# A change to a kernel

A Trainium2 kernel in raw Bass. Each change is traced through the code before it is run; then its result is given, and at the end why.

## The inputs

From the reference program:

~~~python
kernel_name = 'mk_decoder_preln_d4_seqx_r4_55d34e'
~~~

The reference program's inputs, by name, type and shape:

~~~text
x: float32 [8, 100, 256]
ctx_1024: float32 [8, 361, 256]
ctxb_2048x8: float32 [8, 361, 8]
mask_Bx1x1xS2_if1: int32 [8, 1, 1, 361]
mask_BxSxS2_bk0: bool [8, 100, 361]
L0_attn_w_q: float32 [16, 64, 256]
L0_attn_w_k: float32 [16, 64, 256]
L0_attn_w_v: float32 [16, 64, 256]
L0_attn_w_o: float32 [1024, 256]
L0_xattn_Wq: float32 [256, 256]
L0_xattn_bq: float32 [256]
L0_xattn_Wk: float32 [256, 256]
L0_xattn_bk: float32 [256]
L0_xattn_Wv: float32 [256, 256]
L0_xattn_bv: float32 [256]
L0_xattn_Wo: float32 [256, 256]
L0_xattn_bo: float32 [256]
L0_ffn_Ws1: float32 [256, 128]
L0_ffn_Ws2: float32 [128, 256]
L0_ffn_W1: float32 [8, 256, 128]
L0_ffn_W2: float32 [8, 128, 256]
L0_ffn_Wr: float32 [256, 8]
L1_attn_Wq: float32 [256, 256]
L1_attn_bq: float32 [256]
L1_attn_Wk: float32 [256, 256]
L1_attn_bk: float32 [256]
L1_attn_Wv: float32 [256, 256]
L1_attn_bv: float32 [256]
L1_attn_Wo: float32 [256, 256]
L1_attn_bo: float32 [256]
L1_xattn_Wq: float32 [256, 256]
L1_xattn_bq: float32 [256]
L1_xattn_Wk: float32 [256, 256]
L1_xattn_bk: float32 [256]
L1_xattn_Wv: float32 [256, 256]
L1_xattn_bv: float32 [256]
L1_xattn_Wo: float32 [256, 256]
L1_xattn_bo: float32 [256]
L1_ffn_gate_w: float32 [256, 8]
L1_ffn_gate_b: float32 [8]
L1_ffn_w1: float32 [8, 256, 1024]
L1_ffn_b1: float32 [8, 1024]
L1_ffn_w2: float32 [8, 1024, 256]
L1_ffn_b2: float32 [8, 256]
L1_ffn_ws1: float32 [256, 1024]
L1_ffn_bs1: float32 [1024]
L1_ffn_ws2: float32 [1024, 256]
L1_ffn_bs2: float32 [256]
L2_attn_delta: float32 [256, 2, 1]
L2_attn_alpha: float32 [256, 2, 1]
L2_attn_beta: float32 [256, 2, 1]
L2_attn_gamma: float32 [256, 2]
L2_attn_omega: float32 [256]
L2_xattn_Wq: float32 [256, 256]
L2_xattn_Wkv: float32 [512, 256]
L2_xattn_Wout: float32 [256, 256]
L2_ffn_Wr: float32 [8, 256]
L2_ffn_W1: float32 [8, 256, 1024]
L2_ffn_W2: float32 [8, 1024, 256]
L3_attn_q_c: float32 [64, 256]
L3_attn_beta: float32 [16]
L3_attn_Wq: float32 [256, 256]
L3_attn_bq: float32 [256]
L3_attn_Wk: float32 [256, 256]
L3_attn_bk: float32 [256]
L3_attn_Wv: float32 [256, 256]
L3_attn_bv: float32 [256]
L3_attn_Wo: float32 [256, 256]
L3_attn_bo: float32 [256]
L3_xattn_Wq: float32 [256, 256]
L3_xattn_Wk: float32 [256, 256]
L3_xattn_Wv: float32 [256, 256]
L3_xattn_Wo: float32 [256, 256]
L3_xattn_bo: float32 [256]
L3_ffn_Wg: float32 [256, 256]
L3_ffn_bg: float32 [256]
L3_ffn_We: float32 [8, 256, 256]
L3_ffn_be: float32 [8, 256]
~~~

## The kernel

This version passes the check below. Parts that the changes do not touch are left out, as marked.

~~~python
from contextlib import ExitStack
import numpy as np
import concourse.bass as bass
from concourse import mybir
B, S, E = 8, 100, 256
P = 128
KC = E // P
SKV = 361
CH = 121
NCH = 3
PADKV = CH * NCH
LAST = SKV - CH * (NCH - 1)
# ... lines 13 to 22 left out
class Net:
    def __init__(self, nc, ctx, dram):
        self.nc, self.ctx, self.dram = nc, ctx, dram
        self.x = ctx.enter_context(nc.sbuf_tensor("x", [S, B, E], F32))
        self.ident = ctx.enter_context(nc.sbuf_tensor("ident", [P, P], F32))
# ... lines 28 to 31 left out
        self.wide = ctx.enter_context(nc.psum_tensor("wide", [P, 4, 512], F32))
        self.turned = ctx.enter_context(nc.psum_tensor("turned", [P, 2, 512], F32))
        self.summed = ctx.enter_context(nc.psum_tensor("summed", [P, 2, 512], F32))
# ... lines 35 to 106 left out
def l0_attn(net):
    nc, dram = net.nc, net.dram
    H, D, G = 16, 64, 4
    HD = H * D
    MC = HD // P
    PER = MC // 2
    NG = H // G
# ... lines 114 to 131 left out
    with ExitStack() as ctx:
        def sb(name, shape, dt=F32):
            return ctx.enter_context(nc.sbuf_tensor("l0a_" + name, shape, dt))
        wq, wk, wv = (sb(n, [P, KC, HD]) for n in ("wq", "wk", "wv"))
        wo = sb("wo", [P, MC, E])
        causal = sb("causal", [S, S])
        pairs = [(wq[:], dram["l0a_wq"]), (wk[:], dram["l0a_wk"]), (wv[:], dram["l0a_wv"]),
                 (wo[:], dram["l0a_wo"]), (causal[:], dram["causal"])]
# ... lines 140 to 143 left out
        v1 = sb("v1", [S, 2, H, D + 1])
# ... lines 145 to 148 left out
        rs = sb("rs", [S, H])
        y = sb("y", [S, 2, H, D])
        yt = sb("yt", [P, MC, S])
        sem = {n: net.sem("l0a_" + n) for n in (
            "loaded", "var_ready", "std_ready", "xn_ready", "side_psum", "side_done0", "side_done1",
            "s_psum", "s_ready", "p_ready", "pt_psum", "pt_ready", "y_psum", "y_ready")}
        side_done = (sem["side_done0"], sem["side_done1"])
        scored, side, turned, summed = net.wide[:, 0:2, :], net.wide[:, 2:4, :], net.turned, net.summed
# ... lines 157 to 175 left out
        with nc.Block() as block:
# ... lines 177 to 180 left out
            def _(pe):
# ... lines 182 to 205 left out
                            pe.wait_ge(sem["y_ready"], (b + 1) * NG)
# ... lines 207 to 224 left out
                def weigh(b, n, g, slot):
                    if g == 0:
                        wait_read(pe, "v0", b)
                        wait_read(pe, "v1", b)
                    pe.wait_ge(sem["pt_ready"], n + 1)
                    if not isinstance(n, int) or n >= 2:
                        pe.wait_ge(sem["y_ready"], n - 1)
                    for j in range(G):
                        last = pe.matmul(summed[0:S, g % 2, j * (D + 1):(j + 1) * (D + 1)], pt[:, g % 2, j, :],
                                         v1[:, slot, first_head(g) + 2 * j, :], start=True, stop=True)
                    last.then_inc(sem["y_psum"], 1)
                def step(b, slot, g):
# ... lines 237 to 267 left out
            def _(act):
# ... lines 269 to 285 left out
                        act.wait_ge(sem["y_psum"], n - 1)
                    act.activation(pt[:, g % 2], turned[0:S, g % 2, 0:G * S].rearrange("s (j t) -> s j t", j=G), ACT.Copy).then_inc(sem["pt_ready"], 1)
                def step(b, slot, g):
# ... lines 289 to 309 left out
            def _(dve):
# ... lines 311 to 322 left out
                def shift(n, g):
# ... lines 324 to 326 left out
                    one = sc[:, g % 2]
# ... lines 328 to 334 left out
                def divide(n, g, slot):
                    dve.wait_ge(sem["y_psum"], n + 1)
                    got = summed[0:S, g % 2, 0:G * (D + 1)].rearrange("s (j d) -> s j d", j=G)
                    dve.reciprocal(rs[:, g * G:(g + 1) * G].unsqueeze(2), got[:, :, D:D + 1])
                    dve.drain()
                    dve.tensor_tensor(y[:, slot, first_head(g):first_head(g) + 2 * G - 1:2, :], got[:, :, 0:D],
                                      rs[:, g * G:(g + 1) * G].unsqueeze(2).broadcast_to([S, G, D]), ALU.mult).then_inc(sem["y_ready"], 1)
                def step(b, slot, g):
                    n = b * NG + g
                    if has("xt", b) and g == 0:
                        normalise(dve, net, xn[:], b + 1).then_inc(sem["xn_ready"], 1)
                    shift(n, g)
                    for place in range(3):
                        for what in TIMETABLE[g][place]:
                            if has(what, b) and what in BY_VECTOR:
                                piece(what, b + 1 if what in FRONT else b - 1, 1 - slot)
                        if place == 1 and (not isinstance(n, int) or n >= 2):
                            divide(n - 2, (g - 2) % NG, slot if g >= 2 else 1 - slot)
# ... lines 353 to 366 left out
def cross_attn(net, name, H, rope=False, biases=False, mask=None, gate=False):
    nc, dram = net.nc, net.dram
    D = E // H
    HP = P // D
# ... lines 371 to 375 left out
    V = 32 if upright else D + 1
# ... lines 377 to 381 left out
    with ExitStack() as ctx:
        def sb(n, shape, dt=F32):
            return ctx.enter_context(nc.sbuf_tensor(name + "_" + n, shape, dt))
        w = {n: sb(n, [P, KC, E]) for n in ("wq", "wk", "wv", "wo")}
        pairs = [(w[n][:], dram[name + "_" + n]) for n in w]
        headmask = sb("headmask", [P, HP])
        pairs.append((headmask[:], dram[f"headmask{D}"]))
        bo = None
# ... lines 390 to 393 left out
        if name + "_bo" in dram:
            bo = sb("bo", [P, E])
# ... lines 396 to 408 left out
        if mask:
            words = sb("words", [S, 2, dram[mask[0]].shape[-1]], I32)
            bias = sb("bias", [S, 2, SKV])
# ... lines 412 to 416 left out
        qm = sb("qm", [P, 2, KC, HP, S])
        kt = sb("kt", [P, 2, KC, PADKV])
        v1 = sb("v1", [CH, 2, NCH, H, V])
# ... lines 420 to 422 left out
        rs = sb("rs", [S, H])
        y = sb("y", [S, H, D])
        if upright:
            sums = sb("sums", [P, H // 4, S])
        yt = sb("yt", [P, KC, S])
        delta = sb("delta", [S, E])
        mark = sb("mark", [1, 1])
        sem = {n: net.sem(name + "_" + n) for n in (
            "loaded", "ctx0", "ctx1", "mask_used", "var_ready", "std_ready", "cleared", "gate_sum", "gate_ready", "xn_ready",
            "side_psum", "side_done", "front_ready", "s_psum", "m_ready", "p_ready", "pt_psum", "pt_even", "pt_odd",
            "y_psum", "y_ready", "q_ready", "qm_ready")}
        side, summed = net.summed[:, 1, :], net.summed[:, 0, :]
        wide, turned = net.wide, net.turned
# ... lines 436 to 449 left out
                engine.wait_ge(sem["y_psum"], g - 1)
# ... lines 451 to 467 left out
        with nc.Block() as block:
# ... lines 469 to 487 left out
            def _(pe):
# ... lines 489 to 523 left out
                        pe.wait_ge(sem["y_ready"], b + 1)
# ... lines 525 to 528 left out
                            pe.wait_ge(sem["y_ready"], b + 1)
# ... lines 530 to 546 left out
                def weigh(b, g, h, slot):
                    pe.wait_ge(pt_ready[h % 2], b * (H // 2) + h // 2 + 1)
                    if h == 0 and (not isinstance(b, int) or b >= 1):
                        pe.wait_ge(sem["y_ready"], b)
                    for c in range(NCH):
                        if upright:
                            last = pe.matmul(summed[(h % 4) * V:(h % 4 + 1) * V, (h // 4) * S:(h // 4 + 1) * S], v1[:, slot, c, h, :],
                                             pt[:, h % 4, c, :], start=c == 0, stop=c == NCH - 1)
                        else:
                            last = pe.matmul(summed[0:S, h * V:(h + 1) * V], pt[:, h % 4, c, :], v1[:, slot, c, h, :],
                                             start=c == 0, stop=c == NCH - 1)
                    last.then_inc(sem["y_psum"], 1)
                def step(b, slot, i):
# ... lines 560 to 562 left out
                        pe.wait_ge(sem["qm_ready"], b + 1)
# ... lines 564 to 593 left out
            def _(act):
# ... lines 595 to 617 left out
                def take(b):
                    act.wait_ge(sem["y_psum"], (b + 1) * H)
                    act.activation(sums[:], summed[:, 0:H // 4 * S].rearrange("p (a s) -> p a s", s=S), ACT.Copy).then_inc(sem["y_ready"], 1)
                def step(b, slot, i):
# ... lines 622 to 640 left out
            def _(pool):
                def by_head(b, slot, first):
                    pool.wait_ge(sem["q_ready"], b + 1)
                    for m in range(KC):
                        last = pool.tensor_tensor(qm[:, slot, m], qt[:, m, :].unsqueeze(1).broadcast_to([P, HP, S]),
                                                  headmask[:].unsqueeze(2).broadcast_to([P, HP, S]), ALU.mult)
                    last.then_inc(sem["qm_ready"], 1)
# ... lines 648 to 655 left out
            def _(dve):
# ... lines 657 to 670 left out
                def piece(what, n, b, slot):
# ... lines 672 to 703 left out
                    elif what in ("v0", "v1"):
                        dve.wait_ge(sem["side_psum"], n + 1)
                        for c in (0, 1) if what == "v0" else (2,):
                            rows = CH if c < NCH - 1 else LAST
                            got = side[0:rows, (c % 2) * E:(c % 2 + 1) * E].rearrange("s (h d) -> s h d", h=H)
# ... lines 709 to 738 left out
                def divide(bank):
                    got = bank.rearrange("s (h d) -> s h d", h=H)
                    dve.reciprocal(rs[:].unsqueeze(2), got[:, :, D:D + 1])
                    dve.drain()
                    return dve.tensor_tensor(y[:], got[:, :, 0:D], rs[:].unsqueeze(2).broadcast_to([S, H, D]), ALU.mult)
                def divide_batch(b):
                    dve.wait_ge(sem["y_psum"], (b + 1) * H)
                    divide(summed[0:S, 0:H * V]).then_inc(sem["y_ready"], 1)
                def step(b, slot, i):
# ... lines 748 to 778 left out
def cross_attn16(net, name, rope=False, biases=False, key_mask=False, gate=False, load=False):
    nc, dram = net.nc, net.dram
    H, D, V, Q = 16, 16, 32, 4
    NQ = H // Q
    QUADS = B * NQ
    SCALE = D ** -0.5
    R = 32
# ... lines 786 to 791 left out
    with ExitStack() as ctx:
        def sb(n, shape, dt=F32):
            return ctx.enter_context(nc.sbuf_tensor(name + "_" + n, shape, dt))
# ... lines 795 to 797 left out
        keys_pairs, values_pairs, pairs = [(w["wk"][:], dram[name + "_wk"])], [(w["wv"][:], dram[name + "_wv"])], []
# ... lines 799 to 814 left out
        bo = None
        if name + "_bo" in dram:
            bo = sb("bo", [S, E])
# ... lines 818 to 830 left out
        sums = both[:].rearrange("p a k b s -> p (a k b s)").rearrange("p (b g s) -> p b g s", b=B, g=NQ)
# ... lines 832 to 835 left out
        v1 = sb("v1", [CH, B, NCH, H, V])
        mx = sb("mx", [S, 2, P])
        rs = sb("rs", [S, 2, H])
        y = sb("y", [S, 2, H, D])
        yt = sb("yt", [P, 2, KC, S])
        delta = sb("delta", [S, 2, E])
        sem = {n: net.sem(name + "_" + n) for n in (
            "wk_loaded", "wv_loaded", "loaded", "var_ready", "std_ready", "gate_sum", "gate_ready", "ones_ready", "q4_clear", "kt_clear", "mask_ready",
            "unit_psum", "unit0_free", "unit1_free", "unit2_free", "unit3_free", "xn_ready", "xt_ready", "kraw_ready", "qraw_ready",
            "v_psum", "v_ready", "k_ready", "q_ready", "kt0_spread", "kt1_spread", "kt2_spread", "kt3_spread", "q0_spread", "q1_spread", "mask_spread",
            "s_psum", "m_ready", "mt_psum", "q2_ready", "t_even", "t_odd", "p_ready", "w_psum", "sums_ready",
            "back_psum", "y_ready", "yt_psum", "yt_ready", "out_psum", "out_done")}
# ... lines 848 to 851 left out
        wide, weighed = net.wide, net.summed[:, 0, :]
# ... lines 853 to 867 left out
        unit = {what: u for u, what in enumerate(order)}
# ... lines 869 to 873 left out
        with nc.Block() as block:
# ... lines 875 to 907 left out
            def _(pe):
                def project(what):
# ... lines 910 to 968 left out
                def weigh(n):
                    b, g = n // NQ, n % NQ
                    pe.wait_ge(sem["p_ready"], Q * (n + 1))
                    if g == 0 and b >= 1:
                        pe.wait_ge(sem["sums_ready"], b)
                    for c in range(NCH):
                        for j in range(Q):
                            i = TURN[j]
                            last = pe.matmul(weighed[i * V:(i + 1) * V, g * S:(g + 1) * S], v1[0:rows_of(c), b, c, Q * g + i, :],
                                             pt[0:rows_of(c), (Q * n + j) % 8, c, :], start=c == 0, stop=c == NCH - 1)
                    last.then_inc(sem["w_psum"], 1)
                def back(b):
                    pe.wait_ge(sem["sums_ready"], b + 1)
                    if b >= 2:
                        pe.wait_ge(sem["y_ready"], b - 1)
                    for g in range(NQ):
                        last = pe.transpose(wide[0:S, b % 2, g * P:(g + 1) * P], sums[:, b, g, :], net.ident[:])
                    last.then_inc(sem["back_psum"], 1)
                def turn_y(b):
                    pe.wait_ge(sem["y_ready"], b + 1)
                    if b >= 2:
                        pe.wait_ge(sem["yt_ready"], b - 1)
                    for k in range(KC):
                        last = pe.transpose(wide[:, 2 + b % 2, k * S:(k + 1) * S], y[:, b % 2].rearrange("s h d -> s (h d)")[:, k * P:(k + 1) * P], net.ident[0:S, 0:S])
                    last.then_inc(sem["yt_psum"], 1)
                def project_y(b):
                    pe.wait_ge(sem["yt_ready"], b + 1)
                    if b >= 2:
                        pe.wait_ge(sem["out_done"], b - 1)
                    for k in range(KC):
                        last = pe.matmul(net.turned[0:S, b % 2, 0:E], yt[:, b % 2, k, :], w["wo"][:, k, :], start=k == 0, stop=k == KC - 1)
                    last.then_inc(sem["out_psum"], 1)
# ... lines 1001 to 1055 left out
            def _(act):
# ... lines 1057 to 1093 left out
                            act.wait_ge(sem["w_psum"], n - 1)
                        act.activation(pt[:, h % 8], scored[h % 3][0:CH, 0:NCH * S].rearrange("s (c t) -> s c t", c=NCH), ACT.Exp).then_inc(sem["p_ready"], 1)
                def take(b):
                    act.wait_ge(sem["w_psum"], (b + 1) * NQ)
                    act.activation(sums[:, b], weighed[:, 0:NQ * S].rearrange("p (a s) -> p a s", s=S), ACT.Copy).then_inc(sem["sums_ready"], 1)
                def copy_yt(b):
                    act.wait_ge(sem["yt_psum"], b + 1)
                    if b >= 2:
                        act.wait_ge(sem["out_psum"], b - 1)
                    act.activation(yt[:, b % 2], wide[:, 2 + b % 2, 0:KC * S].rearrange("p (k s) -> p k s", k=KC), ACT.Copy).then_inc(sem["yt_ready"], 1)
# ... lines 1104 to 1129 left out
            def _(dve):
# ... lines 1131 to 1146 left out
                def values(b):
                    dve.wait_ge(sem["v_psum"], b + 1)
                    for c0, n in ((0, 2), (2, 1)):
                        rows = rows_of(c0)
                        got = v_bank[c0 // 2][0:rows, b % 2, 0:n * E].rearrange("s (c h d) -> s c h d", c=n, h=H)
# ... lines 1152 to 1231 left out
                def got(b):
                    return wide[0:S, b % 2, 0:H * V].rearrange("s (h d) -> s h d", h=H)
                def invert(b):
                    dve.wait_ge(sem["back_psum"], b + 1)
                    dve.reciprocal(rs[:, b % 2].unsqueeze(2), got(b)[:, :, D:D + 1])
                def divide(b):
                    if b >= 2:
                        dve.wait_ge(sem["yt_psum"], b - 1)
                    dve.tensor_tensor(y[:, b % 2], got(b)[:, :, 0:D], rs[:, b % 2].unsqueeze(2).broadcast_to([S, H, D]), ALU.mult).then_inc(sem["y_ready"], 1)
                def add_bias(b):
                    dve.wait_ge(sem["out_psum"], b + 1)
                    dve.tensor_tensor(delta[:, b % 2], net.turned[0:S, b % 2, 0:E], bo[:], ALU.add).then_inc(sem["out_done"], 1)
                def add(b):
                    if bo is not None:
                        dve.tensor_tensor(net.x[:, b, :], net.x[:, b, :], delta[:, b % 2], ALU.add)
                    else:
                        dve.wait_ge(sem["out_psum"], b + 1)
                        dve.tensor_tensor(net.x[:, b, :], net.x[:, b, :], net.turned[0:S, b % 2, 0:E], ALU.add).then_inc(sem["out_done"], 1)
# ... lines 1250 to 1267 left out
def top_two_vector(dve, net, t, gap_ready, exp_ready, both=None, both_ready=None):
# ... lines 1269 to 1302 left out
def l0_ffn(net):
# ... lines 1304 to 1308 left out
    with ExitStack() as ctx:
        def sb(n, shape, dt=F32):
            return ctx.enter_context(nc.sbuf_tensor("l0f_" + n, shape, dt))
# ... lines 1312 to 1329 left out
        banks = [summed[0:S, 0, 0:E], summed[0:S, 1, 0:E], turned[0:S, 0, 0:E], turned[0:S, 1, 0:E]]
        w_loaded = [sem[f"w{i}"] for i in range(SLOTS)]
        with nc.Block() as block:
            @block.sync
            def _(sp):
# ... lines 1335 to 1340 left out
                with sp.Fori(1, ROUNDS) as r:
                    for slot in range(SLOTS):
                        sp.wait_ge(sem["y_psum"], (SLOTS * (r - 1) + slot + 1) * B)
                        load_expert(SLOTS * r + slot, slot)
            @block.tensor
            def _(pe):
# ... lines 1347 to 1369 left out
                with pe.Fori(0, ROUNDS) as r:
                    first_layer(r, 0)
                    for slot in range(SLOTS):
# ... lines 1373 to 1376 left out
                        for b in range(B):
                            pe.wait_ge(sem["y_added"], e * B + b + 1)
                            pe.matmul(banks[b % 4], hidden[:, slot, b * S:(b + 1) * S], w2[:, slot, :],
                                      start=True, stop=True).then_inc(sem["y_psum"], 1)
            @block.scalar
            def _(act):
                norm_stats_scalar(act, net, sem["var_ready"], sem["std_ready"])
                for b in range(B):
                    act.wait_ge(sem["xt_psum"], b + 1)
                    act.activation(xt[:, :, b * S:(b + 1) * S], turned[:, b % 2, 0:KC * S].rearrange("p (k s) -> p k s", k=KC),
                                   ACT.Copy).then_inc(sem["xt_ready"], 1)
                act.wait_ge(sem["gap_ready"], 1)
                act.activation(t.exp[:], t.gap[:], ACT.Exp).then_inc(sem["exp_ready"], 1)
                act.drain()
                act.activation(relu[0:1, 0, 0:1], t.exp[0:1, 0, :], ACT.Copy).then_inc(sem["h_ready"], 2)
                act.drain()
                with act.Fori(0, ROUNDS) as r:
                    for slot in range(SLOTS):
                        for half in range(2):
# ... lines 1396 to 1398 left out
                            act.activation(hidden[:, slot, half * HALF:(half + 1) * HALF], relu[:, half, :], ACT.Square).then_inc(sem["h_ready"], 1)
            @block.vector
            def _(dve):
# ... lines 1402 to 1414 left out
                dve.tensor_tensor(part[:], t.hot[0][:], t.prob[0][:].broadcast_to([S, B, NE]), ALU.mult)
                dve.tensor_tensor(t.hot[1][:], t.hot[1][:], t.prob[1][:].broadcast_to([S, B, NE]), ALU.mult)
# ... lines 1417 to 1420 left out
                dve.memset(part[0:1, 0, 0:1], 0.0).then_inc(sem["y_added"], len(banks))
                dve.drain()
                with dve.Fori(0, ROUNDS) as r:
                    for slot in range(SLOTS):
                        e = SLOTS * r + slot
                        dve.tensor_copy(weight[:], combine[:, e, :])
                        dve.drain()
                        for b in range(B):
                            dve.wait_ge(sem["y_psum"], e * B + b + 1)
                            dve.scalar_tensor_tensor(out=net.x[:, b, :], in0=banks[b % 4], scalar=weight[:, b:b + 1],
                                                     in1=net.x[:, b, :], op0=ALU.mult, op1=ALU.add).then_inc(sem["y_added"], 1)
                        dve.drain()
# ... lines 1433 to 1447 stand in the diff
        xn = sb("xn", [S, 2, E])
        xt = sb("xt", [P, KC, B, S])
        qk = sb("qk", [S, B, 2 * E])
# ... lines 1451 to 1481 stand in the diff
                load_weights(sp, net, pairs, sem["loaded"])
            @block.tensor
            def _(pe):
                def turn_x(b, slot, first):
                    pe.wait_ge(sem["xn_ready"], b + 1)
                    if not first:
                        pe.wait_ge(sem["xt_ready"], b - 1)
                    for k in range(KC):
                        last = pe.transpose(turned[:, slot, k * S:(k + 1) * S], xn[:, slot, k * P:(k + 1) * P], net.ident[0:S, 0:S])
# ... lines 1491 to 1493 left out
                for b in range(B):
                    pe.wait_ge(sem["xt_ready"], b + 1)
                    if b >= 2:
                        pe.wait_ge(sem["qkv_ready"], b - 1)
                    for w, out in ((wqk, wide[0:S, b % 2, :]), (wv, wide[0:S, 2 + b % 2, 0:E])):
                        for k in range(KC):
                            last = pe.matmul(out, xt[:, k, b, :], w[:, k, :], start=k == 0, stop=k == KC - 1)
# ... lines 1501 to 1556 stand in the diff
                def copy_xt(b, slot, first):
                    act.wait_ge(sem["xt_psum"], b + 1)
                    act.activation(xt[:, :, bass.ds(b, 1), :].rearrange("p k o s -> p k (o s)"),
                                   turned[:, slot, 0:KC * S].rearrange("p (k s) -> p k s", k=KC), ACT.Copy).then_inc(sem["xt_ready"], 1)
                by_pairs(act, B, copy_xt)
                with act.Fori(0, B) as b:
                    act.wait_ge(sem["qkv_ready"], b + 1)
# ... lines 1564 to 1611 stand in the diff
                def normal(b, slot, first):
                    if not first:
                        dve.wait_ge(sem["xt_psum"], b - 1)
                    normalise(dve, net, xn[:, slot, :], b).then_inc(sem["xn_ready"], 1)
                def take(b, slot, first):
                    dve.wait_ge(sem["qkv_psum"], b + 1)
                    dve.tensor_tensor(qk[:, bass.ds(b, 1), :].rearrange("s o n -> s (o n)"), wide[0:S, slot, :], bqk[:], ALU.add)
                    dve.tensor_tensor(v1[:, bass.ds(b, 1), :, 0:D].rearrange("s o h d -> s (o h) d"),
                                      wide[0:S, 2 + slot, 0:E].rearrange("s (h d) -> s h d", h=H),
                                      bv[:].rearrange("s (h d) -> s h d", h=H), ALU.add).then_inc(sem["qkv_ready"], 1)
                by_pairs(dve, B, normal)
                dve.wait_ge(sem["loaded"], n_loaded)
                by_pairs(dve, B, take)
                with dve.Fori(0, B) as b:
                    dve.wait_ge(sem["sq_ready"], b + 1)
                    last = dve.tensor_reduce(norm[:, b, :], sq[:, b, :].rearrange("s (h d) -> s h d", d=D), X_AX, ALU.add)
                dve.drain()
                dve.memset(delta[0:1, 0:1], 0.0).then_inc(sem["sum_ready"], 1)
                dve.wait_ge(sem["root_ready"], 1)
                dve.tensor_scalar(norm[:], norm[:], 1e-8, None, ALU.add)
                dve.drain()
# ... lines 1633 to 1683 stand in the diff
    F = 1024
    FC = F // P
    TOP = 2
    RT = 2
    CR = RT * S
    MOST = B * S // CR
# ... lines 1690 to 1694 left out
    with ExitStack() as ctx:
        def sb(n, shape, dt=F32):
            return ctx.enter_context(nc.sbuf_tensor("l1f_" + n, shape, dt))
# ... lines 1698 to 1723 left out
        place = sb("place", [S, TOP, B])
# ... lines 1725 to 1730 left out
        back = sb("back", [S, TOP * B, E])
# ... lines 1732 to 1751 left out
        with nc.Block() as block:
            @block.sync
            def _(sp):
# ... lines 1755 to 1757 left out
                with sp.Fori(0, NT) as n:
                    sp.dma_start(sorted_x.rearrange("(n r s) d -> n s r d", r=RT, s=S)[n],
                                 zeros[:].unsqueeze(1).broadcast_to([S, RT, E])).then_inc(sem["cleared"], 16)
# ... lines 1761 to 1767 left out
            def _(pool):
                def load_pack(n):
                    pool.indirect_dma_start(out=pack[:, n % 2, :], out_offset=None, in_=dram["l1f_pack"],
                                            in_offset=bass.IndirectOffsetOnAxis(ap=packi[:, n:n + 1], axis=0)).then_inc(w_loaded[n % 2], 16)
                    pool.indirect_dma_start(out=b2[:, n % 2, :], out_offset=None, in_=dram["l1f_b2"],
                                            in_offset=bass.IndirectOffsetOnAxis(ap=experti[:, n:n + 1], axis=0)).then_inc(w_loaded[n % 2], 16)
# ... lines 1774 to 1782 left out
                for n in range(2, NT):
                    pool.wait_ge(sem["y_ready"], n - 1)
# ... lines 1785 to 1947 left out
def l2_attn(net):
    nc, dram = net.nc, net.dram
    N = 2
    with ExitStack() as ctx:
        def sb(n, shape, dt=F32):
            return ctx.enter_context(nc.sbuf_tensor("l2a_" + n, shape, dt))
# ... lines 1954 to 2043 left out
def l2_ffn(net):
# ... lines 2045 to 2047 left out
    TOP = 2
# ... lines 2049 to 2052 left out
    with ExitStack() as ctx:
        def sb(n, shape, dt=F32):
            return ctx.enter_context(nc.sbuf_tensor("l2f_" + n, shape, dt))
# ... lines 2056 to 2070 left out
        place = sb("place", [S, TOP, B])
# ... lines 2072 to 2076 left out
        back = sb("back", [S, TOP * B, E])
# ... lines 2078 to 2231 left out
def l3_attn(net):
    nc, dram = net.nc, net.dram
    H, D, C, T = 16, 16, 64, B
# ... lines 2235 to 2245 left out
    with ExitStack() as ctx:
        def sb(n, shape, dt=F32):
            return ctx.enter_context(nc.sbuf_tensor("l3a_" + n, shape, dt))
        wqk, wv, wo = sb("wqk", [P, KC, 2 * E]), sb("wv", [P, KC, E]), sb("wo", [P, KC, E])
        bqk, bv, bo = sb("bqk", [S, 2 * E]), sb("bv", [S, E]), sb("bo", [S, E])
# ... lines 2251 to 2261 left out
        qk = sb("qk", [S, T, 2 * E])
# ... lines 2263 to 2277 left out
        delta = sb("delta", [S, E])
# ... lines 2279 to 2286 left out
        with nc.Block() as block:
# ... lines 2288 to 2390 left out
            def _(pool):
# ... lines 2392 to 2408 left out
                def weigh(t):
# ... lines 2410 to 2430 left out
            def _(dve):
# ... lines 2432 to 2442 left out
                def take(t):
                    one = qk[:, t, :]
# ... lines 2445 to 2456 left out
                def scores(t):
                    n, at = t + 1, pairs_before(t)
                    dve.tensor_tensor(small[:, 0:n, :], qk[:, 0:n, E:2 * E], qk[:, t, 0:E].unsqueeze(1).broadcast_to([S, n, E]), ALU.mult)
                    dve.drain()
                    last = dve.tensor_reduce(score[:, at:at + n, :], small[:, 0:n, :].rearrange("s t (h d) -> s t h d", h=H), X_AX, ALU.add)
                    if t == T - 1:
                        last.then_inc(sem["scored"], 1)
                    dve.drain()
# ... lines 2465 to 2472 left out
                def shift(t):
                    one = ex[:, t % 2]
# ... lines 2475 to 2503 left out
                def add(t):
                    dve.drain()
                    dve.wait_ge(sem["out_psum"], t + 1)
                    dve.tensor_tensor(delta[:], summed[0:S, t % 2, 0:E], bo[:], ALU.add).then_inc(sem["added"], 1)
                    dve.drain()
                    dve.tensor_tensor(net.x[:, t, :], net.x[:, t, :], delta[:], ALU.add)
# ... lines 2510 to 2520 left out
def l3_ffn(net):
    nc, dram = net.nc, net.dram
    BANKS = NE * E // 512
    with ExitStack() as ctx:
        def sb(n, shape, dt=F32):
            return ctx.enter_context(nc.sbuf_tensor("l3f_" + n, shape, dt))
# ... lines 2527 to 2545 left out
        with nc.Block() as block:
# ... lines 2547 to 2586 left out
            def _(act):
                norm_stats_scalar(act, net, sem["var_ready"], sem["std_ready"])
                def copy_xt(b, slot, first):
                    act.wait_ge(sem["xt_psum"], b + 1)
                    act.activation(xt[:, :, bass.ds(b, 1), :].rearrange("p k o s -> p k (o s)"),
                                   turned[:, slot, 0:KC * S].rearrange("p (k s) -> p k s", k=KC), ACT.Copy).then_inc(sem["xt_ready"], 1)
                by_pairs(act, B, copy_xt)
                for b in range(B):
                    act.wait_ge(sem["top_ready"], b + 1)
                    act.activation(ex[:, b, :], lg[:, b, :], ACT.Exp, bias=ntop[:, b, :], accum_out=sm[:, b, :]).then_inc(sem["ex_ready"], 1)
                act.wait_ge(sem["ht_psum"], 1)
                act.activation(hot_t[:].rearrange("e (a b) s -> e a (b s)", a=2), turned[0:NE, :, 0:4 * S], ACT.Copy).then_inc(sem["ht_ready"], 1)
            @block.vector
            def _(dve):
# ... lines 2601 to 2627 left out
                dve.tensor_tensor(hot[:], expert[:].broadcast_to([S, B, NE]), iota[:], ALU.is_equal).then_inc(sem["hot_ready"], 1)
                dve.drain()
                def choose(b, slot, first):
                    one = acc[:, slot, :]
                    dve.wait_ge(sem["b_psum"], b + 1)
                    dve.tensor_copy(one, summed[0:S, slot, 0:E]).then_inc(sem["b_read"], 1)
# ... lines 2634 to 2648 left out
def more_layouts(a, d, wide, col):
# ... lines 2650 to 2678 left out
    d["l3a_bqk"] = np.concatenate([a["L3_attn_bq"], a["L3_attn_bk"]])
# ... lines 2680 to 2683 left out
    blocks = np.zeros((H, D, H, C), np.float32)
# ... lines 2685 to 2687 left out
    d["l3a_qc"] = np.stack([blocks[m * half:(m + 1) * half, :, m * half:(m + 1) * half].reshape(P, half * C) for m in range(KC)], axis=1)
# ... lines 2689 to 2713 left out
def _layouts(a):
    def wide(w):
        return w.reshape(-1, P, w.shape[-1]).transpose(1, 0, 2)
    def col(b):
        return b.reshape(-1, P).T
    d = {"x": a["x"], "ident": np.eye(P, dtype=np.float32)}
    d["causal"] = np.where(np.arange(S)[:, None] < np.arange(S)[None, :], np.float32(NEG), np.float32(0))
    d["ctxt"] = a["ctx_1024"].transpose(0, 2, 1).reshape(B, KC, P, SKV).transpose(0, 2, 1, 3)
# ... lines 2722 to 2727 stand in the diff
    for k, n in (("l0x", "L0_xattn"), ("l1x", "L1_xattn")):
        for m in "qkvo":
            d[f"{k}_w{m}"] = wide(a[f"{n}_W{m}"])
        for m in "qk":
            d[f"{k}_b{m}"] = col(a[f"{n}_b{m}"])
        for m in "vo":
# ... lines 2734 to 2741 left out
    bits = np.zeros((B, S, -(-SKV // 4) * 4), np.bool_)
    bits[:, :, 0:SKV] = a["mask_BxSxS2_bk0"]
    d["query_mask"] = bits.view(np.int32)
    D = 16
    r = np.arange(P) % D
    inv = (1.0 / np.float32(10000.0) ** (np.arange(0, D, 2, dtype=np.float32) / np.float32(D))).astype(np.float32)
    angle = (np.arange(SKV, dtype=np.float32)[None, :] * inv[r % (D // 2)][:, None]).astype(np.float32)
    d["rope_cos"], d["rope_sin"] = np.cos(angle), np.sin(angle)
    swap = np.zeros((P, P), np.float32)
# ... lines 2751 to 2754 left out
    rows = np.minimum(np.arange(PADKV), SKV - 1)
    d["energy"] = a["ctxb_2048x8"][:, rows].reshape(B * NCH, CH, 8).transpose(1, 0, 2)
    more_layouts(a, d, wide, col)
    return {k: np.ascontiguousarray(v) for k, v in d.items()}
def kernel(**inputs):
# ... lines 2760 to 2762 left out
    arrays = {k + "_dram": v for k, v in _layouts({k: np.asarray(v) for k, v in inputs.items()}).items()}
# ... lines 2764 to 2768 left out
~~~

## The check

Each version is built for the chip and then run in the instruction-level simulator with its race detector on. The run must end, and the outputs must be finite and agree with the reference within bounds. A version can fail by a data race, a semaphore race, a deadlock, NaN or inf, wrong values, a read of memory that it has not written, or a refusal by the build. The simulator fills memory that was never written with NaN and refuses most reads of bytes that still belong to an earlier tile.

## Change 1, to the kernel above

~~~diff
--- before.py
+++ after.py
@@ -1433,15 +1433,15 @@
 @sublayer
 def l1_attn(net):
     nc, dram = net.nc, net.dram
-    H, D, G = 16, 16, 4
-    HP, NG = P // D, H // G
+    H, D, V, Q, R = 16, 16, 32, 4, 32
+    NQ = H // Q
     with ExitStack() as ctx:
         def sb(n, shape, dt=F32):
             return ctx.enter_context(nc.sbuf_tensor("l1a_" + n, shape, dt))
         wqk, wv, wo = sb("wqk", [P, KC, 2 * E]), sb("wv", [P, KC, E]), sb("wo", [P, KC, E])
         bqk, bv, bo = sb("bqk", [S, 2 * E]), sb("bv", [S, E]), sb("bo", [S, E])
-        headmask = sb("headmask", [P, HP])
-        pairs = [(wqk[:], dram["l1a_wqk"]), (wv[:], dram["l1a_wv"]), (wo[:], dram["l1a_wo"]), (headmask[:], dram["headmask16"]),
+        headmask = sb("headmask", [P, 2])
+        pairs = [(wqk[:], dram["l1a_wqk"]), (wv[:], dram["l1a_wv"]), (wo[:], dram["l1a_wo"]), (headmask[:], dram["headmask2"]),
                  (bqk[:], dram["l1a_bqk"].partition_broadcast(S)), (bv[:], dram["l1a_bv"].partition_broadcast(S)),
                  (bo[:], dram["l1a_bo"].partition_broadcast(S))]
         n_loaded = 16 * len(pairs)
@@ -1451,31 +1451,24 @@
         sq = sb("sq", [S, B, 2 * E])
         unit = sb("unit", [S, 2 * E])
         norm = sb("norm", [S, B, 2 * H])
-        qkt = sb("qkt", [P, 2 * KC, S])
-        km = sb("km", [P, KC, HP, S])
-        v1 = sb("v1", [S, B, H, D + 1])
+        qkt = sb("qkt", [P, 2, 2 * KC, S])
+        qm = sb("qm", [P, 2, KC, 2, S])
+        v1 = sb("v1", [S, B, H, V])
         shift = sb("shift", [S, 1])
-        num, den, wt = sb("num", [S, H, S]), sb("den", [S, H, S]), sb("wt", [S, H, S])
+        num, den = sb("num", [S, Q, NQ, S]), sb("den", [S, Q, NQ, S])
+        wt = sb("wt", [S, 2, Q, NQ, S])
+        sums = sb("sums", [P, 2, NQ, S])
         rs = sb("rs", [S, H])
-        y = sb("y", [S, H, D])
-        yt = sb("yt", [P, KC, S])
-        delta = sb("delta", [S, E])
+        y = sb("y", [S, 2, H, D])
+        yt = sb("yt", [P, 2, KC, S])
+        delta = sb("delta", [S, 2, E])
         sem = {n: net.sem("l1a_" + n) for n in (
             "loaded", "var_ready", "std_ready", "xn_ready", "xt_psum", "xt_ready", "qkv_psum", "qkv_ready", "sq_ready", "sum_ready",
-            "root_ready", "qk_ready", "qkt_psum", "qkt_ready", "heads0_ready", "heads1_ready", "cos_psum", "den_ready", "wt_ready", "y_psum", "y_ready",
-            "yt_psum", "yt_ready", "out_psum")}
+            "root_ready", "qk_ready", "qkt_psum", "qkt_ready", "qm_ready", "cos_psum", "den_ready", "wt_ready", "w_psum", "sums_ready",
+            "back_psum", "y_ready", "yt_psum", "yt_ready", "out_psum", "out_done")}
         wide, turned, summed = net.wide, net.turned, net.summed
-        def in_order(engine, step):
-            step(0)
-            with engine.Fori(1, B - 2) as b:
-                step(b)
-            step(B - 2)
-            step(B - 1)
-        def exists(b):
-            return not isinstance(b, int) or 0 <= b < B
-        def by_head(engine, m):
-            return engine.tensor_tensor(km[:, m], qkt[:, KC + m, :].unsqueeze(1).broadcast_to([P, HP, S]),
-                                        headmask[:].unsqueeze(2).broadcast_to([P, HP, S]), ALU.mult)
+        def bank_and_place(h):
+            return (h % 8) // 2, 2 * (h // 8) + h % 2
         with nc.Block() as block:
             @block.sync
             def _(sp):
@@ -1501,56 +1494,70 @@
                     last.then_inc(sem["qkv_psum"], 1)
                 def turn_qk(b):
                     pe.wait_ge(sem["qk_ready"], b + 1)
+                    if b >= 1:
+                        pe.wait_ge(sem["qkt_ready"], b)
                     for c in range(2 * KC):
                         last = pe.transpose(turned[:, 0, c * S:(c + 1) * S],
                                             unit[:, c * P:(c + 1) * P], net.ident[0:S, 0:S])
                     last.then_inc(sem["qkt_psum"], 1)
-                def cosines(b, g):
-                    if g % (NG // KC) == 0:
-                        pe.wait_ge(sem[f"heads{g // (NG // KC)}_ready"], b + 1)
-                    for j in range(G):
-                        h = g * G + j
-                        last = pe.matmul(wide[0:S, g, j * S:(j + 1) * S], km[:, h // HP, h % HP, :], qkt[:, h // HP, :],
-                                         start=True, stop=True)
-                    last.then_inc(sem["cos_psum"], 1)
-                def weigh(b, g):
-                    if g == 0 and exists(b - 1):
+                def cosines(b, pair):
+                    if pair == 0:
+                        pe.wait_ge(sem["qm_ready"], b + 1)
+                    if b >= 1:
+                        pe.wait_ge(sem["wt_ready"], Q * (b - 1) + 2 * pair + 2)
+                    for g in range(NQ):
+                        for i in (2 * pair, 2 * pair + 1):
+                            last = pe.matmul(wide[0:S, i, g * S:(g + 1) * S], qkt[R * i:R * (i + 1), b % 2, KC + g // 2, :],
+                                             qm[R * i:R * (i + 1), b % 2, g // 2, g % 2, :], start=True, stop=True)
+                            if g == NQ - 1:
+                                last.then_inc(sem["cos_psum"], 1)
+                def weigh(b):
+                    pe.wait_ge(sem["wt_ready"], Q * (b + 1))
+                    if b >= 1:
+                        pe.wait_ge(sem["sums_ready"], b)
+                    for g in range(NQ):
+                        for j in range(Q):
+                            i, place = bank_and_place(Q * g + j)
+                            last = pe.matmul(summed[j * V:(j + 1) * V, 0, g * S:(g + 1) * S], v1[:, b, Q * g + j, :], wt[:, b % 2, i, place, :],
+                                             start=True, stop=True)
+                    last.then_inc(sem["w_psum"], 1)
+                def back(b):
+                    pe.wait_ge(sem["sums_ready"], b + 1)
+                    if b >= 1:
                         pe.wait_ge(sem["y_ready"], b)
-                    pe.wait_ge(sem["wt_ready"], b * NG + g + 1)
-                    for h in range(g * G, g * G + G):
-                        last = pe.matmul(summed[0:S, 0, h * (D + 1):(h + 1) * (D + 1)], wt[:, h, :],
-                                         v1[:, bass.ds(b, 1), h, :].rearrange("s o d -> s (o d)"), start=True, stop=True)
-                    if g == NG - 1:
-                        last.then_inc(sem["y_psum"], 1)
+                    for g in range(NQ):
+                        last = pe.transpose(turned[0:S, 1, g * P:(g + 1) * P], sums[:, b % 2, g, :], net.ident[:])
+                    last.then_inc(sem["back_psum"], 1)
                 def turn_y(b):
                     pe.wait_ge(sem["y_ready"], b + 1)
+                    if b >= 1:
+                        pe.wait_ge(sem["out_done"], b)
                     for k in range(KC):
-                        last = pe.transpose(turned[:, 1, k * S:(k + 1) * S],
-                                            y[:].rearrange("s h d -> s (h d)")[:, k * P:(k + 1) * P], net.ident[0:S, 0:S])
+                        last = pe.transpose(summed[:, 1, k * S:(k + 1) * S],
+                                            y[:, b % 2].rearrange("s h d -> s (h d)")[:, k * P:(k + 1) * P], net.ident[0:S, 0:S])
                     last.then_inc(sem["yt_psum"], 1)
                 def project(b):
                     pe.wait_ge(sem["yt_ready"], b + 1)
                     for k in range(KC):
-                        last = pe.matmul(summed[0:S, 1, 0:E], yt[:, k, :], wo[:, k, :], start=k == 0, stop=k == KC - 1)
+                        last = pe.matmul(summed[0:S, 1, E:2 * E], yt[:, b % 2, k, :], wo[:, k, :], start=k == 0, stop=k == KC - 1)
                     last.then_inc(sem["out_psum"], 1)
-                def step(b):
-                    for g in range(NG):
-                        weigh(b, g)
-                        if exists(b + 1):
-                            cosines(b + 1, g)
-                        if exists(b - 1) and g == 0:
-                            turn_y(b - 1)
-                        if exists(b - 1) and g == 2:
-                            project(b - 1)
-                    if exists(b + 2):
+                turn_qk(0)
+                turn_qk(1)
+                for b in range(B + 3):
+                    if b < B:
+                        cosines(b, 0)
+                    if 2 <= b <= B + 1:
+                        back(b - 2)
+                    if b < B:
+                        cosines(b, 1)
+                    if 1 <= b <= B:
+                        weigh(b - 1)
+                    if b >= 3:
+                        project(b - 3)
+                    if 2 <= b <= B + 1:
+                        turn_y(b - 2)
+                    if b + 2 < B:
                         turn_qk(b + 2)
-                turn_qk(0)
-                for g in range(NG):
-                    cosines(0, g)
-                turn_qk(1)
-                in_order(pe, step)
-                turn_y(B - 1)
-                project(B - 1)
             @block.scalar
             def _(act):
                 norm_stats_scalar(act, net, sem["var_ready"], sem["std_ready"])
@@ -1564,48 +1571,54 @@
                     act.activation(sq[:, b, :], qk[:, b, :], ACT.Square).then_inc(sem["sq_ready"], 1)
                 act.wait_ge(sem["sum_ready"], 1)
                 act.activation(norm[:], norm[:], ACT.Sqrt).then_inc(sem["root_ready"], 1)
+                act.preload_act_table_set("natural_log_exp_and_others")
                 def copy_qkt(b):
                     act.wait_ge(sem["qkt_psum"], b + 1)
-                    act.activation(qkt[:], turned[:, 0, 0:2 * KC * S].rearrange("p (k s) -> p k s", k=2 * KC), ACT.Copy).then_inc(sem["qkt_ready"], 1)
-                def logarithm(b, g):
-                    act.wait_ge(sem["cos_psum"], b * NG + g + 1)
-                    act.activation(den[:, g * G:(g + 1) * G, :], wide[0:S, g, 0:G * S].rearrange("s (j t) -> s j t", j=G),
-                                   ACT.Ln, bias=shift[:], scale=-1.0)
-                def scores(groups):
+                    if b >= 2:
+                        act.wait_ge(sem["cos_psum"], Q * (b - 1))
+                    act.activation(qkt[:, b % 2], turned[:, 0, 0:2 * KC * S].rearrange("p (k s) -> p k s", k=2 * KC), ACT.Copy).then_inc(sem["qkt_ready"], 1)
+                def scores(b, pair):
+                    banks = (2 * pair, 2 * pair + 1)
+                    act.wait_ge(sem["cos_psum"], Q * b + 2 * pair + 2)
+                    if b >= 1:
+                        act.wait_ge(sem["wt_ready"], Q * (b - 1) + 2 * pair + 2)
+                    for i in banks:
+                        act.activation(den[:, i], wide[0:S, i, 0:NQ * S].rearrange("s (j t) -> s j t", j=NQ), ACT.Ln, bias=shift[:], scale=-1.0)
+                    for i in banks:
+                        act.activation(num[:, i], wide[0:S, i, 0:NQ * S].rearrange("s (j t) -> s j t", j=NQ), ACT.Square, bias=1.0)
                     act.drain()
-                    for g in groups:
-                        got = wide[0:S, g, 0:G * S].rearrange("s (j t) -> s j t", j=G)
-                        one = den[:, g * G:(g + 1) * G, :]
-                        act.activation(num[:, g * G:(g + 1) * G, :], got, ACT.Square, bias=1.0)
-                        act.activation(one, one, ACT.Exp, scale=-1.0).then_inc(sem["den_ready"], 1)
+                    for i in banks:
+                        act.activation(den[:, i], den[:, i], ACT.Exp, scale=-1.0).then_inc(sem["den_ready"], 1)
                 def copy_yt(b):
                     act.wait_ge(sem["yt_psum"], b + 1)
-                    act.activation(yt[:], turned[:, 1, 0:KC * S].rearrange("p (k s) -> p k s", k=KC), ACT.Copy).then_inc(sem["yt_ready"], 1)
-                def step(b):
-                    for g in range(NG):
-                        if exists(b + 1):
-                            logarithm(b + 1, g)
-                        if exists(b - 1) and g == 0:
-                            copy_yt(b - 1)
-                        if exists(b + 2) and g == NG - 1:
-                            copy_qkt(b + 2)
-                        if exists(b + 1) and g % 2:
-                            scores((g - 1, g))
+                    if b >= 2:
+                        act.wait_ge(sem["out_psum"], b - 1)
+                    act.activation(yt[:, b % 2], summed[:, 1, 0:KC * S].rearrange("p (k s) -> p k s", k=KC), ACT.Copy).then_inc(sem["yt_ready"], 1)
                 copy_qkt(0)
-                for g in range(NG):
-                    logarithm(0, g)
                 copy_qkt(1)
-                scores(range(NG))
-                in_order(act, step)
-                copy_yt(B - 1)
+                for b in range(B + 3):
+                    if b < B:
+                        scores(b, 0)
+                    if b >= 3:
+                        copy_yt(b - 3)
+                    if b < B:
+                        scores(b, 1)
+                    if b + 2 < B:
+                        copy_qkt(b + 2)
             @block.gpsimd
             def _(pool):
                 pool.wait_ge(sem["loaded"], n_loaded)
-                with pool.Fori(0, B) as b:
+                for b in range(B):
                     pool.wait_ge(sem["qkt_ready"], b + 1)
-                    by_head(pool, 1).then_inc(sem["heads1_ready"], 1)
+                    if b >= 2:
+                        pool.wait_ge(sem["cos_psum"], Q * (b - 1))
+                    for m in range(KC):
+                        last = pool.tensor_tensor(qm[:, b % 2, m], qkt[:, b % 2, m, :].unsqueeze(1).broadcast_to([P, 2, S]),
+                                                  headmask[:].unsqueeze(2).broadcast_to([P, 2, S]), ALU.mult)
+                    last.then_inc(sem["qm_ready"], 1)
             @block.vector
             def _(dve):
+                dve.memset(v1[:, :, :, D + 1:V], 0.0)
                 dve.memset(v1[:, :, :, D:D + 1], 1.0)
                 dve.memset(shift[:], 1.1)
                 norm_stats_vector(dve, net, sem["var_ready"], sem["std_ready"])
@@ -1633,51 +1646,52 @@
                 dve.reciprocal(norm[:], norm[:])
                 dve.drain()
                 def shorten(b):
-                    if not (isinstance(b, int) and b == 0):
+                    if b >= 1:
                         dve.wait_ge(sem["qkt_psum"], b)
-                    dve.tensor_tensor(unit[:].rearrange("s (h d) -> s h d", d=D), qk[:, bass.ds(b, 1), :].rearrange("s o (h d) -> s (o h) d", d=D),
-                                      norm[:, bass.ds(b, 1), :].rearrange("s o h -> s (o h)").unsqueeze(2).broadcast_to([S, 2 * H, D]),
-                                      ALU.mult).then_inc(sem["qk_ready"], 1)
-                def lower_heads(b):
-                    dve.wait_ge(sem["qkt_ready"], b + 1)
-                    by_head(dve, 0).then_inc(sem["heads0_ready"], 1)
-                def weights(b, groups):
-                    for g in groups:
-                        dve.wait_ge(sem["den_ready"], b * NG + g + 1)
-                        dve.tensor_tensor(wt[:, g * G:(g + 1) * G, :], den[:, g * G:(g + 1) * G, :], num[:, g * G:(g + 1) * G, :],
-                                          ALU.mult).then_inc(sem["wt_ready"], 1)
+                    dve.tensor_tensor(unit[:].rearrange("s (h d) -> s h d", d=D), qk[:, b, :].rearrange("s (h d) -> s h d", d=D),
+                                      norm[:, b, :].unsqueeze(2).broadcast_to([S, 2 * H, D]), ALU.mult).then_inc(sem["qk_ready"], 1)
+                def weights(b, pair):
+                    if b >= 2:
+                        dve.wait_ge(sem["w_psum"], b - 1)
+                    for i in (2 * pair, 2 * pair + 1):
+                        dve.wait_ge(sem["den_ready"], Q * b + i + 1)
+                        dve.tensor_tensor(wt[:, b % 2, i], den[:, i], num[:, i], ALU.mult).then_inc(sem["wt_ready"], 1)
+                def take(b):
+                    dve.wait_ge(sem["w_psum"], b + 1)
+                    if b >= 2:
+                        dve.wait_ge(sem["back_psum"], b - 1)
+                    dve.tensor_copy(sums[:, b % 2], summed[:, 0, 0:NQ * S].rearrange("p (g s) -> p g s", g=NQ)).then_inc(sem["sums_ready"], 1)
                 def divide(b):
-                    dve.wait_ge(sem["y_psum"], b + 1)
-                    got = summed[0:S, 0, 0:H * (D + 1)].rearrange("s (h d) -> s h d", h=H)
+                    dve.wait_ge(sem["back_psum"], b + 1)
+                    if b >= 2:
+                        dve.wait_ge(sem["yt_psum"], b - 1)
+                    got = turned[0:S, 1, 0:H * V].rearrange("s (h d) -> s h d", h=H)
                     dve.tensor_scalar(rs[:].unsqueeze(2), got[:, :, D:D + 1], 1e-6, None, ALU.add)
                     dve.drain()
                     dve.reciprocal(rs[:], rs[:])
                     dve.drain()
-                    dve.tensor_tensor(y[:], got[:, :, 0:D], rs[:].unsqueeze(2).broadcast_to([S, H, D]), ALU.mult).then_inc(sem["y_ready"], 1)
+                    dve.tensor_tensor(y[:, b % 2], got[:, :, 0:D], rs[:].unsqueeze(2).broadcast_to([S, H, D]), ALU.mult).then_inc(sem["y_ready"], 1)
                 def add(b):
                     dve.wait_ge(sem["out_psum"], b + 1)
-                    dve.tensor_tensor(delta[:], summed[0:S, 1, 0:E], bo[:], ALU.add)
-                    dve.drain()
-                    dve.tensor_tensor(net.x[:, b, :], net.x[:, b, :], delta[:], ALU.add)
-                    dve.drain()
-                def step(b):
-                    if exists(b + 2):
+                    dve.tensor_tensor(delta[:, b % 2], summed[0:S, 1, E:2 * E], bo[:], ALU.add).then_inc(sem["out_done"], 1)
+                    dve.drain()
+                    dve.tensor_tensor(net.x[:, b, :], net.x[:, b, :], delta[:, b % 2], ALU.add)
+                shorten(0)
+                shorten(1)
+                for b in range(B + 3):
+                    if 2 <= b <= B + 1:
+                        divide(b - 2)
+                    if b < B:
+                        weights(b, 0)
+                    if 1 <= b <= B:
+                        take(b - 1)
+                    if b + 2 < B:
                         shorten(b + 2)
-                    if exists(b + 1):
-                        weights(b + 1, range(NG // 2))
-                    if exists(b - 1):
-                        add(b - 1)
-                    divide(b)
-                    if exists(b + 2):
-                        lower_heads(b + 2)
-                    if exists(b + 1):
-                        weights(b + 1, range(NG // 2, NG))
-                for b in range(2):
-                    shorten(b)
-                    lower_heads(b)
-                weights(0, range(NG))
-                in_order(dve, step)
-                add(B - 1)
+                    if b >= 3:
+                        add(b - 3)
+                    if b < B:
+                        weights(b, 1)
+                dve.drain()
 @sublayer
 def l1_ffn(net):
     nc, dram = net.nc, net.dram
@@ -2722,6 +2736,7 @@
     for D in (16, 64):
         d[f"headmask{D}"] = (np.arange(P)[:, None] // D == np.arange(P // D)[None, :]).astype(np.float32)
     d["maskone"] = (np.arange(P)[:, None] % 32 == 17).astype(np.float32)
+    d["headmask2"] = ((np.arange(P)[:, None] % 32) // 16 == np.arange(2)[None, :]).astype(np.float32)
     for n in ("q", "k", "v"):
         d["l0a_w" + n] = wide(a["L0_attn_w_" + n].reshape(-1, E).T)
     d["l0a_wo"] = wide(a["L0_attn_w_o"])
~~~

### Trace

1. Hunks in order.
 - Header: `V, Q, R = 32, 4, 32`, `NQ` = 4; `headmask` becomes [128, 2] from new `headmask2`.
 - Buffers: two slots for `qkt`, `wt`, `y`, `yt`, `delta`; new `qm`, `sums`; `v1` is 32 wide; semaphores `qm_ready`, `w_psum`, `sums_ready`, `back_psum`, `out_done` replace the heads pair and `y_psum`.
 - PE: `cosines` by row tile into `wide` banks 0..3, `weigh` into `summed` bank 0, `back` into `turned` bank 1, `turn_y` and `project` into `summed` bank 1, `turn_qk` into `turned` bank 0.
 - ACT: a table preload, `scores` by pair, slotted copies. Pool: `qm`. DVE: an extra memset, `take`, a new schedule, a final drain. Layouts: `headmask2`.

2. Do cosines and weights agree on heads? Bank i, place g uses chunk g//2, rows 32i..32i+31 and mask g%2. A chunk holds 8 heads of 16 rows, so the head is 8(g//2)+2i+g%2. `bank_and_place(13)` gives (2, 3), and 8+4+1 = 13. `headmask2` is `(p % 32)//16 == j`, which picks the right half. The stationary operand is k (`KC + g // 2`), the moving one is masked q, so rows are keys and columns queries, as `weigh` contracts over keys.

3. Are the row tiles safe? Row tile i starts at partition 32i in both operands, K = 32, and writes bank i only. The Trainium skill's PSUM page warns of different row tiles writing one bank; here they use distinct banks. Each output is a 100-column slice, 400 columns in all, below 512.

4. `weigh` and `back`. Output partitions 32j..32j+31 hold head 4g+j, with M = 32 and N = 100. Each matmul has start and stop, so cleared bits lose nothing. `v1` columns: 0..15 from `take(b, slot, first)`, 16 set to 1, 17..31 set to 0 by `dve.memset(v1[:, :, :, D + 1:V], 0.0)`; no column stays unwritten. `back` transposes [128, 100] to [100, 128] four times, filling 512 columns; `got` splits them as head 4g+j, width 32. That matches.

5. Cosine counts. `cos_psum` rises once per bank at g = 3: 4b+2 after pair 0, 4b+4 after pair 1. `scores` waits for exactly these. `den_ready` and `wt_ready` rise 4 per b. At b = 1, pair 0, PE waits `wt_ready` >= 2: weights of banks 0 and 1 at b = 0 are done, hence their Exps. Are both PSUM reads done by then? The Ln and Square both precede `act.drain()`, and Exp follows it. The banks are free. The same wait in `scores` protects `den` and `num`; the drain orders Ln before the in-place Exp.

6. Can `qkt` or `qm` be overwritten early? `copy_qkt(2)` waits `cos_psum` >= 4, all of cosines(0), which itself waited `qm_ready` >= 1, so Pool's read of slot 0 is over too. Pool at b = 2 has the same wait before writing `qm` slot 0. `turn_qk(b)` waits `qkt_ready` >= b for its bank, and `shorten(b)` waits `qkt_psum` >= b for `unit`.

7. `summed` bank 1 now has three users. `project(0)` waits `yt_ready` 1, after ACT's read of columns 0..199. `add(0)` reads 256..511 after `out_psum` 1; PE's next write there is `turn_y(1)`, which waits `out_done` >= 1. ACT's `copy_yt(1)` needs `yt_psum` 2, hence comes after that DVE read. PE, ACT and DVE take strict turns. Between k = 0 and k = 1 of `project` nothing else starts in the bank, so accumulation holds.

8. Bank 0 of `summed`: `weigh(b)` waits `sums_ready` >= b, after `take(b-1)`. `turned` bank 1: `back(b)` waits `y_ready` >= b, after both reads in `divide(b-1)`. Earlier uses of `turned` and `wide` are behind the `qk_ready` chain, which DVE raises after the q/k/v reads.

9. Slots. `wt`: `weights(2)` waits `w_psum` >= 1. `sums`: `take(2)` waits `back_psum` >= 1. `y`: `divide(2)` waits `yt_psum` >= 1. `yt`: `copy_yt(2)` waits `out_psum` >= 1. Is single `rs` exposed, as divide(0) and divide(1) have no drain between at trips 2 and 3? `divide(1)` waits `back_psum` 2, and `back(1)` waited `y_ready` 1, so the read has ended. In `add`, a drain separates `delta` from its reader.

10. Deadlock, first trips. PE does turn_qk(0) on shorten(0); turn_qk(1) needs `qk_ready` 2 and `qkt_ready` 1; shorten(1) needs only `qkt_psum` 1. Trip 0: cosines(0), scores(0), weights(0); shorten(2) needs `qkt_psum` 2, already issued; turn_qk(2) needs `qk_ready` 3 and `qkt_ready` 2. It closes.

11. Trip 5. PE: cosines(5,0) needs `wt_ready` 18 and `qm_ready` 6, from trips 4 and 3. back(3) needs `sums_ready` 4 (take(3), trip 4) and `y_ready` 3 (trip 4). cosines(5,1) and weigh(4) need `wt_ready` 20, trip 4's end. project(2) needs `yt_ready` 3, copy_yt(2) after scores(5,0), whose cosines are issued. turn_y(3) needs `y_ready` 4 from divide(3), first on DVE this trip, and `out_done` 3 from add(2). DVE reaches add(2) through weights(5,0), take(4) with `w_psum` 5, and shorten(7) with `qkt_psum` 7; PE supplies all of these before turn_y(3). turn_qk(7) needs `qk_ready` 8, before that add. No cycle.

12. Last trips. Trip 8: weigh(7), back(6), project(5), turn_y(6), take(7). Trip 9: back(7), divide(7), project(6), turn_y(7). Trip 10: copy_yt(7), project(7), add(7), drain. All eight batches finish.

13. Leftovers. `dve.memset(delta[0:1, 0:1], 0.0)` now covers [1, 1, 256]: in bounds, and ended before `add(0)`. Could the preload harm results? It comes after the Sqrt; the set holds both exp and ln, and Copy appears in every set. Whether Square is in it the Trainium skill does not say, but the build puts a load before activations that need one. The builder method itself has no definition printed. Space: sublayer buffers come to roughly 110 KiB per partition, far below the limit with `x` at 8 KiB.

14. Weighing: no fault was found. The riskiest new access is PE, ACT and DVE sharing `summed` bank 1, closed by `pe.wait_ge(sem["out_done"], b)` and `pe.wait_ge(sem["yt_ready"], b + 1)`. The residual doubt is the preload call. The forecast is a pass.

Verdict before the run: it passes the check (chance of passing: 88 in 100).

### Result

The version passed the check. It also gave the right result on a Trainium2 chip.

## Why change 1 passed

A near version failed with a data race:

~~~text
RaceCondition: Single-core race (core 0)
WRITE(l1a_delta) without proper synchronization with prior op READ(l1a_delta) which is DVE instruction #748, but this WRITE is only synchronized with DVE instructions through #747.
Prior Instruction I-6321 : DVE TensorTensor out=[dt.float32@x_set+1536:[[2048, 100], [1, 256]]] in=[dt.float32@x_set+1536:[[2048, 100], [1, 256]], dt.float32@l1a_delta_set:[[256, 100], [1, 256]]] op=AluOpType.add 
[cut]
~~~

From that version to this one:

~~~diff
--- before.py
+++ after.py
@@ -1462,5 +1462,5 @@
         y = sb("y", [S, 2, H, D])
         yt = sb("yt", [P, 2, KC, S])
-        delta = sb("delta", [S, E])
+        delta = sb("delta", [S, 2, E])
         sem = {n: net.sem("l1a_" + n) for n in (
             "loaded", "var_ready", "std_ready", "xn_ready", "xt_psum", "xt_ready", "qkv_psum", "qkv_ready", "sq_ready", "sum_ready",
@@ -1674,7 +1674,7 @@
                 def add(b):
                     dve.wait_ge(sem["out_psum"], b + 1)
-                    dve.tensor_tensor(delta[:], summed[0:S, 1, E:2 * E], bo[:], ALU.add).then_inc(sem["out_done"], 1)
-                    dve.drain()
-                    dve.tensor_tensor(net.x[:, b, :], net.x[:, b, :], delta[:], ALU.add)
+                    dve.tensor_tensor(delta[:, b % 2], summed[0:S, 1, E:2 * E], bo[:], ALU.add).then_inc(sem["out_done"], 1)
+                    dve.drain()
+                    dve.tensor_tensor(net.x[:, b, :], net.x[:, b, :], delta[:, b % 2], ALU.add)
                 shorten(0)
                 shorten(1)
~~~

The easiest place to break is the reuse of `delta` by consecutive `add` calls on DVE. Through trip 9, `divide(b - 2)` puts drains between them. At trip 10 only `add(b - 3)` runs. So between the last `tensor_tensor` of `add(6)`, which reads `delta`, and the first of `add(7)`, which writes it, no drain stands. `dve.wait_ge(sem["out_psum"], b + 1)` does not help: `project(7)` depends on `y_ready` and `out_done`, and neither is raised by that last read.

The near version had one `delta`. Its message fits exactly: the prior reader has `x_set+1536`, and 1536 = 6 × 256, so it is `add(6)`. The blamed write is therefore the one in `add(7)`, synchronized only through #747. The message does not print that writer, but only `add(7)` writes `delta` afterwards.

Here `delta[:, b % 2]` sends `add(7)` to slot 1. Its last reader is `add(5)`, and the `dve.drain()` inside `add(6)` comes after that read. The rule, from the message, is that a write must be ordered after the earlier read even on the same engine. In the replaced code, `add` ended with its own `dve.drain()`. That drain is gone, and the second slot takes over its protection.

The trace in hindsight. The forecast was right, but the trace missed the tightest hazard. Step 9 walks `wt`, `sums`, `y` and `yt`, then says of `delta` only "a drain separates `delta` from its reader". That is true for the read after the write. It leaves open the next `add` writing after that read, which at trip 10 rests on the second slot. Step 12 lists trip 10 correctly but does not ask what orders `add(7)` after `add(6)`. Step 14 names `summed` bank 1 instead; its closing lines hold.

The counts in steps 5, 10 and 11 recount correctly. Step 13 rested on an unprinted builder method; the result settles that the preload builds and that results are right.

To carry over. When a trailing drain is removed from a repeated DVE helper, check the write of its scratch buffer against the previous call's read on every trip. Include the last trips, where neighbouring calls that supplied drains no longer run.
